# A change to a kernel

A Trainium2 kernel in raw Bass. Each change is traced through the code before it is run; then its result is given, and at the end why.

## The inputs

The reference program's inputs, by name, type and shape:

~~~text
x: float32 [6250, 128]
src: int32 [206250]
dst: int32 [206250]
edge_type_9: int32 [206250]
L0_gnn_W_msg: float32 [128, 128]
L0_gnn_b_msg: float32 [128]
L0_gnn_edge_embed: float32 [9, 128]
L0_gnn_W_ih: float32 [384, 128]
L0_gnn_W_hh: float32 [384, 128]
L0_gnn_b_ih: float32 [384]
L0_gnn_b_hh: float32 [384]
L1_gnn_fc_weight: float32 [128, 128]
L1_gnn_attn: float32 [1, 1, 128]
L1_gnn_eps: float32 [1]
~~~

## The kernel

This version passes the check below. Parts that the changes do not touch are left out, as marked.

~~~python
from contextlib import ExitStack, contextmanager
import concourse.bass as bass
from concourse import mybir
F32 = mybir.dt.float32
F16 = mybir.dt.float16
BF16 = mybir.dt.bfloat16
I32 = mybir.dt.int32
ALU = mybir.AluOpType
ACT = mybir.ActivationFunctionType
AX = mybir.AxisListType
RMAX = bass.bass_isa.ReduceOp.max
P = 128
CHUNK = 7
NC = 4
GROUP = CHUNK * NC
STEP = 4
NS = GROUP // STEP
EXPAND = 5
TURN = 6
HALF = 3
NODES = P
QUAD = 4
W = 6
CG = P // W
ROWS = CG * W
GB = ROWS // CG
BATCH = 7
RING = 2 * BATCH
CB = 3
GATHERED = 22
LN_EPS = 1e-5
LEAK = 0.2
FAR = 1.0e6
def graph_layers(nc, x, src, dst, edge_type, W_msg, b_msg, edge_embed, W_ih, W_hh, b_ih, b_hh,
                 fc_weight, attn, eps, out):
    N, D = x.shape
    E = src.shape[0]
    NT = edge_embed.shape[0]
    assert D == P and W_ih.shape == (3 * D, D)
    NG = -(-E // (P * GROUP))
    TILES = NG * GROUP
    QN = QUAD * NODES
    NQ = -(-N // QN)
    NTL = NQ * QUAD
    SPANS = -(-N // P)
    NPAD = NTL * NODES
    MAXB = NG * SPANS
    KW = -(-(MAXB + 1) // P)
    GC = NG - GATHERED
    BESIDE = GATHERED - 1
    CT = GC * GROUP
    CGN = CT // CG
    NBK = -(-CT // ROWS)
    CTX = NBK * P
    LO = P - NT
    HI = -(-N // LO)
    HW = HI * W
    PW = 3 * D + NT
    XROW = PW + 1
    WIDE = max(NPAD, NTL * D, HI * ROWS, 4 * CTX)
    assert CT == CGN * CG and CGN % 2 == 0 and BESIDE + 2 < CGN // 2 and (2 * CG) % RING == 0 and (2 * CG) % CB == 0
    assert N + P <= NPAD + 1 and HW <= 512 and PW <= 512 and NBK <= 16 and 3 * CTX <= NTL * D
    assert N * 2203 < 2 ** 24 and all(n * 2203 >> 18 == n // LO for n in range(N))
    rows = nc.dram_tensor("rows", [NPAD, 2 * D], F32).ap()
    parts = nc.dram_tensor("parts", [NPAD, 3 * D], BF16).ap()
    first_of = nc.dram_tensor("first_of", [1, P * KW], I32).ap()
    column_of = nc.dram_tensor("column_of", [1, P * KW], I32).ap()
    first_row = nc.dram_tensor("first_row", [1, P * KW], F32).ap()
    dst_rows = nc.dram_tensor("dst_rows", [P, TILES], F32).ap()
    NBT = -(-TILES // P)
    dst_row = nc.dram_tensor("dst_row", [1, NBT * P * P], F32).ap()
    x_rows = nc.dram_tensor("x_rows", [N, 3 * D], BF16).ap()
    src_rows = nc.dram_tensor("src_rows", [P, TILES], I32).ap()
    type_rows = nc.dram_tensor("type_rows", [P, TILES], F16).ap()
    dst_left = nc.dram_tensor("dst_left", [TILES, P], F32).ap()
    with ExitStack() as whole:
        def sb(name, shape, dt, ctx=whole):
            return ctx.enter_context(nc.sbuf_tensor(name, shape, dt))
        def psum(name, shape, dt, ctx):
            return ctx.enter_context(nc.psum_tensor(name, shape, dt))
        def sem(name):
            return whole.enter_context(nc.semaphore(name))
        nodes = sb("nodes", [NODES, NTL, D], F32)
        work = sb("work", [P, WIDE], F32)
        sums = sb("sums", [P, max(NPAD, 4 * CTX)], F32)
# ... lines 86 to 111 left out
        def every_body(eng):
            bodies = eng.value_load(bodies_i[0:1, 0:1], min_val=1, max_val=MAXB)
            with eng.Fori(0, bodies) as k:
                yield k
        def node_of(eng, k):
            return eng.value_load(first_of[:, bass.ds(k, 1)], min_val=0, max_val=N - 1)
        def column(eng, k):
            return eng.value_load(column_of[:, bass.ds(k, 1)], min_val=0, max_val=TILES - GROUP)
# ... lines 120 to 126 left out
        with ExitStack() as ph:
# ... lines 128 to 130 left out
            def wide(where, i):
                return where[0:ROWS, i * CTX:(i + 1) * CTX].rearrange("p (b e) -> p b e", e=P)
# ... lines 133 to 222 left out
            def in_banks(b):
                return t_ps[:, b // 4, b % 4 * ROWS:(b % 4 + 1) * ROWS]
            with nc.Block() as block:
                @block.sync
                def _(sp):
# ... lines 228 to 262 left out
                    if br:
                        sp.dma_start(dst_left[bf * ROWS:CT, :], left_f[0:br, bf, :]).then_inc(left_out, 16)
                    sp.wait_ge(dst_done, 1)
                    sp.dma_start(dst_left[CT:TILES, :].rearrange("t e -> (t e)").rearrange("(g p j) -> p g j", p=P,
                                                                                       j=GROUP),
                                 dst_t[:, CT:TILES].rearrange("p (g j) -> p g j", j=GROUP)).then_inc(left_out, 16)
                    sp.dma_start(dst_rows, dst_t[:]).then_inc(dst_out, 16)
                    sp.dma_start(src_rows, src_i[:]).then_inc(dst_out, 16)
# ... lines 271 to 311 left out
                def _(act):
# ... lines 313 to 326 left out
                    def copy_table(j):
                        act.wait_ge(turned, j + 1)
                        whole_banks = NBK // 4
                        rest = NBK % 4 * ROWS
                        if rest:
                            act.copy(tab[:, j, whole_banks * 4 * ROWS:NBK * ROWS], t_ps[:, whole_banks, 0:rest])
                        act.copy(tab[:, j, 0:whole_banks * 4 * ROWS].rearrange("p (b c) -> p b c", b=whole_banks),
                                 t_ps[:, 0:whole_banks, 0:4 * ROWS]).then_inc(turned_out, 1)
                    def cut_high(i):
                        b0, b1 = half_b[i]
                        act.wait_ge(stage_in[i], 16 * (1 + (i == 1 and xr > 0)))
                        act.copy(x_parts[0:LO, b0:b1, 0:D], stage[0:LO, b0:b1, :]).then_inc(hi_cut, 1)
                    def cut_mid(i):
                        b0, b1 = half_b[i]
                        act.wait_ge(rest_cut, i + 1)
                        act.copy(x_parts[0:LO, b0:b1, D:2 * D], stage[0:LO, b0:b1, :]).then_inc(mid_cut, 1)
# ... lines 343 to 354 left out
                def _(pe):
                    def turn(what):
                        for b in range(NBK):
                            t = pe.transpose(in_banks(b), what[:, b, :], ident[0:ROWS, 0:ROWS])
                        t.then_inc(turned, 1)
# ... lines 360 to 365 left out
                    pe.matmul(small_ps[0:ROWS, 0:NBK], head_of[0:ROWS, :, :].rearrange("p g t -> p (g t)"),
                              base_f[0:ROWS, :], start=True, stop=True).then_inc(head_summed, 1)
                    pe.matmul(small_ps[0:1, 128:128 + NBK * GB], ones[0:ROWS, :],
                              heads[0:ROWS, :, :].rearrange("p b g -> p (b g)"), start=True, stop=True
# ... lines 370 to 385 left out
                def _(dve):
# ... lines 387 to 401 left out
                    dve.tensor_copy(row_f[:, 0:1], row_i[:, 0:1])
                    dve.tensor_scalar(row_i[:, 1:2], row_i[:, 0:1], 43.0, None, ALU.mult).then_inc(coding, 1)
                    dve.wait_ge(coding, 1)
                    dve.tensor_single_scalar(row_i[:, 1:2], row_i[:, 1:2], 8, ALU.arith_shift_right
# ... lines 406 to 421 left out
                    dve.tensor_tensor(heads[0:ROWS, :, :],
                                      base_f[0:ROWS, :].unsqueeze(2).to_broadcast([ROWS, NBK, GB]),
                                      head_of[0:ROWS, :, 0].unsqueeze(1).to_broadcast([ROWS, NBK, GB]), ALU.mult
                                      ).then_inc(base_done, 1)
                    dve.tensor_scalar(scaled_i, src_w, 2203.0, None, ALU.mult).then_inc(coding, 1)
                    dve.wait_ge(coding, 4)
                    dve.tensor_single_scalar(high_i, scaled_i, 18, ALU.arith_shift_right).then_inc(coding, 1)
# ... lines 429 to 444 left out
                    dve.tensor_tensor(away, near, from_head[0:ROWS, :].unsqueeze(2).to_broadcast(shape), ALU.add
                                      ).then_inc(coding, 1)
                    dve.tensor_scalar(good, near, float(W), None, ALU.is_lt).then_inc(coding, 1)
                    dve.wait_ge(coding, 9)
                    dve.scalar_tensor_tensor(out=good, in0=near, scalar=0.0, in1=good, op0=ALU.is_ge, op1=ALU.mult
# ... lines 450 to 478 left out
                    dve.tensor_reduce(ext[:, NG:2 * NG], dst_t[:].rearrange("p (g j) -> p g j", j=GROUP),
                                      AX.X, ALU.max).then_inc(ext_done, 1)
                    dve.tensor_reduce(ext[:, 0:NG], dst_t[:].rearrange("p (g j) -> p g j", j=GROUP),
                                      AX.X, ALU.min).then_inc(ext_done, 1)
# ... lines 483 to 490 left out
                    dve.wait_ge(ext_done, 4)
                    dve.tensor_scalar(ext[:, 0:NG], ext[:, 0:NG], -1.0, None, ALU.mult).then_inc(ext_done, 1)
                    for i, (b0, b1) in enumerate(half_b):
                        dve.wait_ge(mid_cut, i + 1)
# ... lines 495 to 500 left out
                    dve.wait_ge(ext_reduced, 1)
                    dve.tensor_scalar(low[:], ext_all[:, 0:NG], -1.0, None, ALU.mult).then_inc(prep, 1)
                    dve.tensor_tensor(span_f[:], ext_all[:, NG:2 * NG], ext_all[:, 0:NG], ALU.add).then_inc(prep, 1)
                    dve.wait_ge(prep, 4)
# ... lines 505 to 507 left out
                    dve.wait_ge(prep, 6)
                    dve.tensor_scalar(nwin[:], win_i[:], 1.0, None, ALU.add).then_inc(prep, 1)
                    dve.wait_ge(prep, 7)
                    dve.tensor_tensor_scan(upto[:], unit[:], nwin[:], 0.0, ALU.mult, ALU.add).then_inc(prep, 1)
# ... lines 512 to 539 left out
                    dve.tensor_tensor(of_k[:, 2, :], k_f[:], of_k[:, 2, :], ALU.subtract).then_inc(prep, 1)
                    dve.tensor_scalar(of_k[:, 1, :], of_k[:, 1, :], low[:, 0:1], None, ALU.add).then_inc(prep, 1)
                    dve.wait_ge(prep, 19)
                    dve.scalar_tensor_tensor(out=first_k[:], in0=of_k[:, 2, :], scalar=float(P), in1=of_k[:, 1, :],
# ... lines 544 to 546 left out
                    dve.wait_ge(prep, 20)
                    dve.tensor_scalar(first_k[:], first_k[:], float(N - 1), None, ALU.min).then_inc(tables_done, 1)
                    dve.wait_ge(tables_done, 2)
                    dve.tensor_copy(first_ki[:], first_k[:]).then_inc(prep, 1)
# ... lines 551 to 553 left out
        with layer0 as ph:
# ... lines 555 to 583 left out
            added = sem("added0")
            body_added = sem("body_added")
# ... lines 586 to 590 left out
            idx_in = [sem(f"idx_in0_{c}") for c in range(NC)]
            gathered = [sem(f"gathered0_{c}") for c in range(NC)]
            dl_done = sem("dl_done0")
            hot_done = sem("hot_done0")
            summed = sem("summed0")
            drained = sem("drained")
            ft, fr = N // NODES, N % NODES
            PAIRS = CGN // 2
            POST, BLOCKS = 5, 2
            TILE_AT = {5 + 36 * n // GROUP: n for n in range(GROUP)}
            HOT_AT = {1 + 10 * c: c for c in range(NC)}
            POST_AT, ADD_AT = 2, 2 * CG - RING
            assert max(TILE_AT) < 2 * CG and len(TILE_AT) == GROUP
            @contextmanager
            def every_left(eng):
                trips = eng.value_load(trips_i[0:1, 0:1], min_val=1, max_val=2 * MAXB)
                with eng.Fori(0, trips) as k:
                    yield k
            @contextmanager
            def every_rest(eng):
                trips = eng.value_load(rest_i[0:1, 0:1], min_val=1, max_val=2 * MAXB)
                with eng.Fori(0, trips) as k:
                    yield k
            with nc.Block() as block:
                @block.sync
                def _(sp):
# ... lines 617 to 619 left out
                    with every_left(sp) as k:
# ... lines 621 to 630 left out
                        for c in range(NC):
                            sp.wait_ge(summed, NC * k + c + 1)
                            sp.sem_inc(body_begun, 1)
                            sp.dma_start(idx[:, c, :], src_rows[:, bass.ds(col + c * CHUNK, CHUNK)]
# ... lines 635 to 661 left out
                def _(dve):
                    def columns_of(g, h):
                        dve.tensor_copy(now[:, h, :, :], tab[:, :, bass.ds(CG * g, CG)]).then_inc(now_done, 1)
                    def add_group(g, at):
                        dve.wait_ge(posted, g + 3)
                        dve.wait_ge(added, 2 * g + 2)
                        dve.tensor_tensor(sums[:, bass.ds(at, P)], sums[:, bass.ds(at, P)], out_ps[:, 0:P], ALU.add
                                          ).then_inc(added, 1)
                        dve.tensor_tensor(counts[:, bass.ds(at, P)], counts[:, bass.ds(at, P)],
                                          out_ps[0:NT, P:2 * P], ALU.add).then_inc(added, 1)
                    def place_of(g, h):
                        dve.tensor_scalar(place[0:ROWS, h, :], iota_f[0:ROWS, :],
                                          column_no[0:ROWS, :, :].rearrange("p b g -> p (b g)")[:, bass.ds(g, 1)],
                                          None, ALU.is_equal).then_inc(place_done, 1)
                    def base_of(g):
                        return dve.value_load(base_i[:].rearrange("o b g -> o (b g)")[:, bass.ds(g, 1)],
                                              min_val=0, max_val=N - 1)
                    def begin_body(j, now_at):
                        dve.wait_ge(body_in, 64 * j + 64)
                        dve.wait_ge(hot_done, NC * j + 1)
                        dve.tensor_scalar(dl[:], dst_now[:], first_now[:], None, ALU.subtract).then_inc(dl_done, 1)
                        dve.sem_inc(body_begun, 1)
                        dve.reg_mov(now_at, dve.value_load(at_now[0:1, 0:1], min_val=0, max_val=N - 1))
                    def make_hot(j, c):
                        if c == 0:
                            dve.wait_ge(dl_done, j + 1)
                        dve.wait_ge(summed, NC * j + c + NC - 1)
                        dve.tensor_tensor(
                            got[:, c, :, 3 * D:PW],
                            type_now[:, c * CHUNK:(c + 1) * CHUNK].unsqueeze(2).to_broadcast([P, CHUNK, NT]),
                            iota_f[:, 0:NT].unsqueeze(1).to_broadcast([P, CHUNK, NT]), ALU.is_equal)
                        dve.tensor_tensor(
                            hot[:, c % 2, :, :],
                            iota_f[:].unsqueeze(1).to_broadcast([P, CHUNK, P]),
                            dl[:, c * CHUNK:(c + 1) * CHUNK].unsqueeze(2).to_broadcast([P, CHUNK, P]),
                            ALU.is_equal).then_inc(hot_done, 1)
                        if c == NC - 1:
                            dve.wait_ge(hot_done, NC * j + NC + 1)
                            dve.sem_inc(body_taken, 1)
                    def add_body(j, at, groups):
                        dve.wait_ge(body_posted, j + 3)
                        dve.wait_ge(added, 2 * groups + 2)
                        dve.wait_ge(body_added, 2 * j + 4)
                        dve.tensor_tensor(sums[:, bass.ds(at, P)], sums[:, bass.ds(at, P)], body_ps[:, 0:P], ALU.add
                                          ).then_inc(body_added, 1)
                        dve.tensor_tensor(counts[:, bass.ds(at, P)], counts[:, bass.ds(at, P)],
                                          body_ps[0:NT, P:2 * P], ALU.add).then_inc(body_added, 1)
                    body_at, last_at = dve.alloc_register("body_at"), dve.alloc_register("last_at")
                    dve.reg_mov(body_at, 0)
                    dve.reg_mov(last_at, 0)
                    def make_pair(k, first, beside):
                        for h in range(2):
                            g = 2 * k + h
                            dve.wait_ge(now_done, g + 1)
                            if not (first and h == 0):
                                dve.sem_inc(at_begun, 1)
                            at = None if first else base_of(g - 2)
                            for t in range(CG):
                                n, s = 2 * CG * k + CG * h + t, (CG * h + t) % RING
                                if beside and CG * h + t == 0:
                                    begin_body(k - 1, body_at)
                                if beside and CG * h + t in HOT_AT:
                                    make_hot(k - 1, HOT_AT[CG * h + t])
                                if beside and CG * h + t == ADD_AT:
                                    add_body(k - 2, dve.snap(last_at, min_val=0, max_val=N - 1), 2 * k - 1)
                                    dve.reg_mov(last_at, body_at)
                                if t % BATCH == 0:
                                    if not first or CG * h + t >= RING:
                                        dve.wait_ge(counted, n - BATCH)
                                    dve.tensor_tensor(
                                        left[:, s:s + BATCH, LO:P],
                                        now[:, h, 2, t:t + BATCH].unsqueeze(2).to_broadcast([P, BATCH, NT]),
                                        iota_f[:, 0:NT].unsqueeze(1).to_broadcast([P, BATCH, NT]), ALU.is_equal)
                                dve.tensor_scalar(left[:, s, 0:LO], iota_h[:, 0:LO], now[:, h, 0, t:t + 1], None,
                                                  ALU.is_equal)
                                dve.tensor_scalar(right[:, s, :], codes_f[:], now[:, h, 1, t:t + 1], None,
                                                  ALU.is_equal).then_inc(made, 1)
                                if t == 2 * BATCH - 1:
                                    if not (first and h == 0):
                                        dve.wait_ge(made, CG * g)
                                    columns_of(g + 1, 1 - h)
                            if not first:
                                add_group(g - 2, at)
                            if not (first and h == 0):
                                place_of(g - 1, 1 - h)
                    dve.sem_inc(added, 2)
                    dve.sem_inc(body_added, 2)
                    dve.sem_inc(body_taken, 1)
                    dve.sem_inc(hot_done, 1)
                    dve.memset(body_s[:], 0.0).then_inc(zeroed0, 1)
                    columns_of(0, 0)
                    make_pair(0, True, False)
                    dve.wait_ge(zeroed0, 3)
                    with dve.Fori(1, BESIDE + 1) as k:
                        make_pair(k, False, True)
                    with dve.Fori(BESIDE + 1, PAIRS) as k:
                        make_pair(k, False, False)
                    add_group(CGN - 2, base_of(CGN - 2))
                    place_of(CGN - 1, 1)
                    add_group(CGN - 1, base_of(CGN - 1))
                    add_body(BESIDE - 1, dve.snap(last_at, min_val=0, max_val=N - 1), CGN)
                    with every_rest(dve) as k:
                        j = k + BESIDE
                        begin_body(j, body_at)
                        for c in range(NC):
                            make_hot(j, c)
                        add_body(j, dve.snap(body_at, min_val=0, max_val=N - 1), CGN)
                @block.scalar
                def _(act):
                    def copy_sums(g, h):
                        act.wait_ge(applied, g + 1)
                        act.wait_ge(posted, g + 1)
                        act.copy(turned_s[0:ROWS, h, :], span_ps[0:ROWS, h, 0:PW]).then_inc(s_copied, 1)
                    def drain(j):
                        act.wait_ge(summed, NC * j + NC + NC)
                        act.wait_ge(body_posted, j + 2)
                        act.copy(body_s[:], sum_ps[:, 0:PW]).then_inc(drained, 1)
                    def copy_pair(k, first, beside):
                        for h in range(2):
                            g = 2 * k + h
                            for t in range(CG):
                                n = 2 * CG * k + CG * h + t
                                act.wait_ge(counted, n + 1)
                                if t == 0 and not first:
                                    act.wait_ge(applied, g - 1)
                                act.copy(cols_sb[:, h, :, t * W:(t + 1) * W],
                                         c_ps[:, (CG * h + t) % CB, 0:HW].rearrange("p (h d) -> p h d", d=W)
                                         ).then_inc(c_copied, 1)
                                if t == BLOCKS and not first:
                                    copy_sums(g - 2, h)
                    act.sem_inc(s_copied, 2)
                    act.sem_inc(drained, 1)
                    copy_pair(0, True, False)
                    with act.Fori(1, BESIDE + 1) as k:
                        copy_pair(k, False, True)
                        drain(k - 1)
                    with act.Fori(BESIDE + 1, PAIRS) as k:
                        copy_pair(k, False, False)
                    copy_sums(CGN - 2, 0)
                    copy_sums(CGN - 1, 1)
                    with every_rest(act) as k:
                        j = k + BESIDE
                        drain(j)
                @block.tensor
                def _(pe):
                    def apply(g, h, b0, b1):
                        for b in range(b0, b1):
                            mm = pe.matmul(span_ps[0:ROWS, h, 0:PW], cols_sb[:, h, b, :], x_parts[:, b, 0:PW],
                                           start=(b == 0), stop=(b == HI - 1))
                            if b == HI - 1:
                                mm.then_inc(applied, 1)
                    def ready(g):
                        pe.wait_ge(c_copied, CG * g + CG)
                        pe.wait_ge(s_copied, g + 1)
                    def post(g, h):
                        pe.wait_ge(s_copied, g + 3)
                        pe.wait_ge(place_done, g + 1)
                        pe.wait_ge(added, 2 * g + 2)
                        for i in range(3):
                            pe.matmul(out_ps[:, 0:P], turned_s[0:ROWS, h, i * D:(i + 1) * D], place[0:ROWS, h, :],
                                      start=(i == 0), stop=(i == 2))
                        pe.matmul(out_ps[0:NT, P:2 * P], turned_s[0:ROWS, h, 3 * D:PW], place[0:ROWS, h, :],
                                  start=True, stop=True).then_inc(posted, 1)
                    def sum_tile(j, n):
                        c, i = n // CHUNK, n % CHUNK
                        if i == 0:
                            pe.wait_ge(gathered[c], 16 * CHUNK * j + 16 * CHUNK)
                            pe.wait_ge(hot_done, NC * j + c + 2)
                        if n == 0:
                            pe.wait_ge(drained, j + 1)
                        mm = pe.matmul(sum_ps[:, 0:PW], hot[:, c % 2, i, :], got[:, c, i, 0:PW],
                                       start=(n == 0), stop=(n == GROUP - 1))
                        if i == CHUNK - 1:
                            mm.then_inc(summed, 1)
                    def post_body(j):
                        pe.wait_ge(drained, j + 2)
                        pe.wait_ge(body_added, 2 * j + 4)
                        for i in range(3):
                            pe.matmul(body_ps[:, 0:P], body_s[:, i * D:(i + 1) * D], ident[:],
                                      start=(i == 0), stop=(i == 2))
                        pe.matmul(body_ps[0:NT, P:2 * P], body_s[:, 3 * D:PW], ident[:],
                                  start=True, stop=True).then_inc(body_posted, 1)
                    def count_pair(k, first, beside):
                        steps = CG - BLOCKS
                        for h in range(2):
                            g = 2 * k + h
                            for t in range(CG):
                                n, s = 2 * CG * k + CG * h + t, (CG * h + t) % RING
                                pe.wait_ge(made, n + 1)
                                if not first or CG * h + t >= CB:
                                    pe.wait_ge(c_copied, n - CB + 1)
                                pe.matmul(c_ps[:, (CG * h + t) % CB, 0:HW], left[:, s, :], right[:, s, :],
                                          start=True, stop=True).then_inc(counted, 1)
                                if t >= BLOCKS and not (first and h == 0):
                                    if t == BLOCKS:
                                        ready(g - 1)
                                    apply(g - 1, 1 - h, HI * (t - BLOCKS) // steps, HI * (t - BLOCKS + 1) // steps)
                                if t == POST and not first:
                                    post(g - 2, h)
                                if beside and CG * h + t == POST_AT:
                                    post_body(k - 2)
                                if beside and CG * h + t in TILE_AT:
                                    sum_tile(k - 1, TILE_AT[CG * h + t])
                    pe.sem_inc(posted, 2)
                    pe.sem_inc(summed, NC)
                    pe.sem_inc(body_posted, 1)
                    count_pair(0, True, False)
                    pe.wait_ge(zeroed0, 3)
                    with pe.Fori(1, BESIDE + 1) as k:
                        count_pair(k, False, True)
                    with pe.Fori(BESIDE + 1, PAIRS) as k:
                        count_pair(k, False, False)
                    ready(CGN - 1)
                    apply(CGN - 1, 1, 0, HI)
                    post(CGN - 2, 0)
                    post(CGN - 1, 1)
                    post_body(BESIDE - 1)
                    with every_rest(pe) as k:
                        for n in range(GROUP):
                            sum_tile(k + BESIDE, n)
                        post_body(k + BESIDE)
        with ExitStack() as ph:
# ... lines 884 to 911 left out
            def cols_of(q):
                return slice(q * QN, (q + 1) * QN)
            with nc.Block() as block:
                @block.tensor
                def _(pe):
                    def turn_y(q):
                        pe.wait_ge(y_done, 4 * q + 8)
                        pe.wait_ge(y_copied, q + 1)
                        if q < 2:
                            pe.wait_ge(xt_copied, NQ + 2)
                        for i in range(QUAD):
                            tile = q * QUAD + i
                            pe.matmul(deg_ps[:, tile:tile + 1], counts[:, tile * NODES:(tile + 1) * NODES],
                                      ones[0:NT, :], start=True, stop=True)
                            t = pe.transpose(turn_ps[:, q % 2, i * NODES:(i + 1) * NODES],
                                             work[:, tile * NODES:(tile + 1) * NODES], ident[:])
                        t.then_inc(y_turned, 1)
# ... lines 929 to 936 left out
                    for q in range(NQ):
# ... lines 938 to 947 left out
                        pe.wait_ge(msg_copied, q + 2)
                        pe.matmul(r_ps[:, 0:QN], wT[:, 2, :], msg[:], start=False, stop=True).then_inc(gates, 1)
                        pe.matmul(i_ps[:, 0:QN], wT[:, 4, :], msg[:], start=True, stop=True).then_inc(gates, 1)
                        pe.matmul(z_ps[:, 0:QN], wT[:, 3, :], msg[:], start=False, stop=True).then_inc(gates, 1)
                        if q:
                            turn_y(q - 1)
# ... lines 954 to 956 left out
                    def copy_y(q):
                        act.wait_ge(y_turned, q + 1)
                        act.copy(nodes[:, q * QUAD:(q + 1) * QUAD, :],
                                 turn_ps[:, q % 2, :].rearrange("p (i f) -> p i f", f=D)).then_inc(y_copied, 1)
# ... lines 961 to 984 left out
                def _(dve):
                    def stats_of(q):
                        dve.wait_ge(y_copied, q + 3)
                        if q:
                            dve.wait_ge(aggr_done, QUAD * q)
                        for i in range(QUAD):
                            dve.bn_stats(stats[:, i, :], nodes[:, q * QUAD + i, :]).then_inc(stats_done, 1)
                        for i in range(QUAD):
                            dve.wait_ge(stats_done, QUAD * q + i + 1)
                            dve.bn_aggr(moments[:, q * QUAD + i, :], stats[:, i, :]).then_inc(aggr_done, 1)
# ... lines 995 to 1017 left out
                    dve.wait_ge(aggr_done, NTL)
                    dve.tensor_scalar(rstd[:], moments[:, :, 1], LN_EPS, None, ALU.add).then_inc(spread, 1)
                    dve.tensor_scalar(rdeg[:], deg_ps[:, 0:NTL], 1.0, None, ALU.max).then_inc(stats_done, 1)
                    dve.wait_ge(stats_done, NTL + 1)
                    dve.reciprocal(rdeg[:], rdeg[:])
                    dve.wait_ge(spread, 2)
                    dve.reciprocal(rstd[:], rstd[:])
        def each_quad(eng, quad):
            if NQ > 1:
                with eng.Fori(0, NQ // 2) as h:
                    for b in range(2):
                        quad(h, b)
            if NQ % 2:
                quad(NQ // 2, 0)
# ... lines 1032 to 1110 left out
                    def copy_quad(h, b):
                        q = h * 2 + b
                        act.wait_ge(f_turned, q + 1)
                        act.wait_ge(p_done, q + 1)
                        act.copy(f_s[:, b, :], f_ps[:, b, 0:QN]).then_inc(f_copied, 1)
                        act.wait_ge(p_done, q + 3)
                        act.copy(proj[:, bass.ds(q * QUAD, QUAD), :], p_ps[:, b, :, :])
                        act.wait_ge(parts_out[b], 16 * h + 16)
                        act.copy(split[:, b, :, 0, :], p_ps[:, b, :, :]).then_inc(p_copied, 1)
                    each_quad(act, copy_quad)
                @block.gpsimd
                def _(pool):
                    pool.wait_ge(d_copied, 1 + (last_m > 0))
                    pool.dma_start(dst_row[:, 0:full_b * P * P].rearrange("o (b p e) -> p (o b) e", p=P, e=P),
                                   d_row[:, 0:full_b, :]).then_inc(d_out, 16)
                    if last_m:
                        pool.dma_start(dst_row[:, full_b * P * P:full_b * P * P + last_m * P]
                                       .rearrange("o (p e) -> (o p) e", e=P), d_row[0:last_m, full_b, :]
                                       ).then_inc(d_out, 16)
                    pool.wait_ge(d_out, 16 * (1 + (last_m > 0)))
# ... lines 1131 to 1135 left out
                    def store_quad(h, b):
                        q = h * 2 + b
                        t = bass.ds(q * QUAD, QUAD)
                        sp.wait_ge(normed, QUAD * q + QUAD)
                        sp.dma_start(rows_q[:, t, D:2 * D], nodes[:, t, :]).then_inc(feat_out, 16)
                        sp.wait_ge(p_copied, q + 3)
                        sp.dma_start(rows_q[:, t, 0:D], proj[:, t, :]).then_inc(proj_out, 16)
                        sp.wait_ge(cut, 3 * q + 3)
                        sp.dma_start(parts_q[:, t, :, :], split[:, b, :, :, :]).then_inc(parts_out[b], 16)
# ... lines 1145 to 1149 left out
        with ExitStack() as ph:
# ... lines 1151 to 1198 left out
            LATE = 2
            with nc.Block() as block:
                @block.sync
                def _(sp):
                    def load_first(k):
                        sp.dma_start(first_t[:], first_row[:, bass.ds(k, 1)].to_broadcast([P, 1])).then_inc(first_in, 16)
                    def load_dst(c, col):
                        sp.dma_start(dst_b[:, c, :],
                                     dst_row[:, bass.ds(col * P + c * STEP * P, STEP * P)].to_broadcast([P, STEP * P])
                                     ).then_inc(dst_in[c], 16)
                    def load_idx(c, col):
                        sp.dma_start(idx1[:, c, :], src_rows[:, bass.ds(col + c * STEP, STEP)]).then_inc(idx_in[c], 16)
                    def load_window(h, at):
                        sp.dma_start(win[:, h, :, :].rearrange("p s f -> p (s f)"), parts[bass.ds(at, P), :]
                                     ).then_inc(win_in[h], 16)
# ... lines 1214 to 1221 left out
                    with every_body(sp) as k:
# ... lines 1223 to 1233 left out
                        for c in range(NS):
                            if c in (0, HALF + 1):
                                sp.wait_ge(er_done, NS * k + (HALF if c == 0 else NS) + 1)
                                sp.sem_inc(body_begun, 1)
                                load_window(c > 0, at_next)
# ... lines 1239 to 1254 left out
                def _(pool):
                    with every_body(pool) as k:
                        for c in range(NS):
                            pool.wait_ge(idx_in[c], 16 * k + 16)
                            pool.sem_inc(chunk_begun, 1)
                            pool.wait_ge(summed, NS * k + c + 1)
                            pool.sem_inc(chunk_begun, 1)
                            for i in range(STEP):
                                pool.indirect_dma_start(
                                    got[:, c, i, :], None, rows,
                                    bass.IndirectOffsetOnAxis(ap=idx1[:, c, i:i + 1], axis=0)
                                ).then_inc(gathered[c], 16)
                @block.vector
                def _(dve):
                    def weigh(c, n):
                        dve.wait_ge(w_done, n + 3)
                        for i in range(STEP):
                            at = c * STEP + i
                            m = dve.tensor_scalar(whot[:, c, i, :], iota_f[:], dl[:, at:at + 1], w_s[:, c, i:i + 1],
                                                  ALU.is_equal, ALU.mult)
                        m.then_inc(whot_done, 1)
                    def er_of(c):
                        return er_ps[:, c, :].rearrange("p (i f) -> p i f", f=D)
                    def larger(c, n):
                        dve.wait_ge(leaked, n + 2)
                        dve.tensor_tensor(l_s[:], r_s[:], er_of(c), ALU.max).then_inc(l_done, 1)
                    def score(c, n):
                        dve.wait_ge(l_done, n + 3)
                        for i in range(STEP):
                            mm = dve.tensor_tensor_reduce(l_s[:, i, :], l_s[:, i, :], a_all[:], 1.0, 0.0,
                                                          ALU.mult, ALU.add, e_s[:, c, i:i + 1])
                        mm.then_inc(e_done, 1)
                    def gated(c, n):
                        dve.wait_ge(gate_done, n + 2)
                        dve.wait_ge(e_done, n + 2)
                        dve.tensor_tensor(eg_s[:, c, :], e_s[:, c, :], gate_s[:, c, :], ALU.mult
                                          ).then_inc(eg_done, 1)
                    def add_body(at, k):
                        dve.wait_ge(summed, NS * k + NS)
                        dve.tensor_tensor(sums[:, bass.ds(at, P)], sums[:, bass.ds(at, P)],
                                          sum_ps[:, 0:P], ALU.add).then_inc(added, 1)
# ... lines 1296 to 1354 left out
                    def match(c, k):
                        m = NS * k + c
                        act.wait_ge(dst_in[c], 16 * k + 16)
                        act.wait_ge(less_done, k + 1)
                        act.wait_ge(hot_done, m + 1)
                        act.activation(apart1[:], dst_b[:, c, :], ACT.Abs, bias=less[:]).then_inc(apart_done, 1)
                        act.wait_ge(apart_done, m + 1)
                        act.wait_ge(er_done, m - TURN + 1)
                        act.activation(hot_t[:, c, :], apart1[:], ACT.Relu, scale=-1.0, bias=one1[:]
                                       ).then_inc(hot_done, 1)
                    def weight(c, n):
                        act.wait_ge(eg_done, n + 2)
                        act.activation(w_s[:, c, :], eg_s[:, c, :], ACT.Sigmoid).then_inc(w_done, 1)
                    def offset(k):
                        act.wait_ge(first_in, 16 * k + 16)
                        act.wait_ge(apart_done, NS * k)
                        act.activation(less[:], first_t[:], ACT.Identity, scale=-1.0, bias=pos[:]).then_inc(less_done, 1)
# ... lines 1372 to 1399 left out
                    def expand(c, k):
                        m = NS * k + c
                        if c in (0, HALF):
                            pe.wait_ge(win_in[c > 0], 16 * k + 16)
                        pe.wait_ge(hot_done, m + 2)
                        for i in range(STEP):
                            for part in range(3):
                                mm = pe.matmul(er_ps[:, c, i * D:(i + 1) * D], hot_t[:, c, i * P:(i + 1) * P],
                                               win[:, int(c >= HALF), part, :], start=(part == 0), stop=(part == 2))
                        mm.then_inc(er_done, 1)
                    def sum_rows(c, n):
                        pe.wait_ge(whot_done, n + 3)
                        for i in range(STEP):
                            mm = pe.matmul(sum_ps[:, 0:P], got[:, c, i, D:2 * D], whot[:, c, i, :],
                                           start=(c == 0 and i == 0), stop=(c == NS - 1 and i == STEP - 1))
                        mm.then_inc(summed, 1)
# ... lines 1416 to 1435 left out
        with ExitStack() as ph:
# ... lines 1437 to 1444 left out
            S = 2 + 2 * QUAD
            HERE = NTL * 3 // 4 // QUAD * QUAD + QUAD if NQ > 4 else NTL
            def normalise(eng, tiles, done):
                for t in tiles:
                    eng.tensor_scalar(nodes[:, t, :], nodes[:, t, :], moments[:, t, 0:1], rstd[:, t:t + 1],
                                      ALU.subtract, ALU.mult).then_inc(done, 1)
            with nc.Block() as block:
                @block.tensor
                def _(pe):
                    for q in range(NQ):
                        if q >= 2:
                            pe.wait_ge(steps, S * (q - 2) + 2)
                        for i in range(QUAD):
                            tile = q * QUAD + i
                            t = pe.transpose(m_ps[:, q % 2, i, :], sums[:, tile * NODES:(tile + 1) * NODES], ident[:])
                        t.then_inc(m_turned, 1)
                @block.scalar
                def _(act):
                    act.wait_ge(spread, 1)
                    act.activation(rstd[:], rstd[:], ACT.Sqrt).then_inc(spread, 1)
                @block.vector
                def _(dve):
# ... lines 1467 to 1483 left out
                    dve.wait_ge(steps, S * NQ + 1)
                    dve.tensor_scalar(rstd[:], moments[:, :, 1], LN_EPS, None, ALU.add).then_inc(spread, 1)
                    dve.wait_ge(spread, 2)
                    dve.reciprocal(rstd[:], rstd[:]).then_inc(spread, 1)
# ... lines 1488 to 1491 left out
                def _(pool):
                    pool.wait_ge(spread, 4)
                    normalise(pool, range(HERE, NTL), finished_pool)
# ... lines 1495 to 1515 left out
_INS = ['x', 'src', 'dst', 'edge_type_9', 'L0_gnn_W_msg', 'L0_gnn_b_msg', 'L0_gnn_edge_embed', 'L0_gnn_W_ih',
        'L0_gnn_W_hh', 'L0_gnn_b_ih', 'L0_gnn_b_hh', 'L1_gnn_fc_weight', 'L1_gnn_attn', 'L1_gnn_eps']
def kernel(**inputs):
# ... lines 1519 to 1524 left out
    for name in _INS:
        a = _np.ascontiguousarray(inputs[name])
        arrays[f"in_{name}_dram"] = a
        args.append(nc.dram_tensor(f"in_{name}_dram", a.shape, _mybir.dt.from_np(a.dtype), kind="ExternalInput").ap())
    out = nc.dram_tensor("out_0_dram", inputs['x'].shape, _mybir.dt.float32, kind="ExternalOutput").ap()
# ... lines 1530 to 1533 left out
~~~

## The check

Each version is built for the chip and then run in the instruction-level simulator with its race detector on. The run must end, and the outputs must be finite and agree with the reference within bounds. A version can fail by a data race, a semaphore race, a deadlock, NaN or inf, wrong values, a read of memory that it has not written, or a refusal by the build. The simulator fills memory that was never written with NaN and refuses most reads of bytes that still belong to an earlier tile.

## Change 1, to the kernel above

~~~diff
--- before.py
+++ after.py
@@ -27,7 +27,9 @@
 BATCH = 7
 RING = 2 * BATCH
 CB = 3
-GATHERED = 22
+GATHERED = 19
+ROUND = 4
+PER_ROUND = 3
 LN_EPS = 1e-5
 LEAK = 0.2
 FAR = 1.0e6
@@ -58,7 +60,7 @@
     PW = 3 * D + NT
     XROW = PW + 1
     WIDE = max(NPAD, NTL * D, HI * ROWS, 4 * CTX)
-    assert CT == CGN * CG and CGN % 2 == 0 and BESIDE + 2 < CGN // 2 and (2 * CG) % RING == 0 and (2 * CG) % CB == 0
+    assert CT == CGN * CG and CGN % 2 == 0 and BESIDE % PER_ROUND == 0 and (2 * CG) % RING == 0 and (2 * CG) % CB == 0
     assert N + P <= NPAD + 1 and HW <= 512 and PW <= 512 and NBK <= 16 and 3 * CTX <= NTL * D
     assert N * 2203 < 2 ** 24 and all(n * 2203 >> 18 == n // LO for n in range(N))
     rows = nc.dram_tensor("rows", [NPAD, 2 * D], F32).ap()
@@ -597,10 +599,16 @@
             ft, fr = N // NODES, N % NODES
             PAIRS = CGN // 2
             POST, BLOCKS = 5, 2
-            TILE_AT = {5 + 36 * n // GROUP: n for n in range(GROUP)}
-            HOT_AT = {1 + 10 * c: c for c in range(NC)}
-            POST_AT, ADD_AT = 2, 2 * CG - RING
-            assert max(TILE_AT) < 2 * CG and len(TILE_AT) == GROUP
+            ROUNDS = BESIDE // PER_ROUND
+            SPACE = 2 * CG * ROUND // PER_ROUND
+            TILE_AT = {SPACE * u + 5 + (SPACE - 6) * n // GROUP: (u, n) for u in range(PER_ROUND) for n in range(GROUP)}
+            HOT_AT = {SPACE * u + 1 + SPACE // NC * c: (u, c) for u in range(PER_ROUND) for c in range(NC)}
+            BEGIN_AT = {SPACE * u: u for u in range(PER_ROUND)}
+            POST_AT = {SPACE * u + 2: u - 1 for u in range(PER_ROUND)}
+            ADD_AT = {SPACE * u + SPACE // 2: u - 1 for u in range(PER_ROUND)}
+            DRAIN_AT = {SPACE * u + SPACE - 1: u for u in range(PER_ROUND)}
+            assert len(TILE_AT) == GROUP * PER_ROUND and max(TILE_AT) < 2 * CG * ROUND
+            assert 1 + ROUNDS * ROUND <= PAIRS and 2 * CG * ROUND == SPACE * PER_ROUND
             @contextmanager
             def every_left(eng):
                 trips = eng.value_load(trips_i[0:1, 0:1], min_val=1, max_val=2 * MAXB)
@@ -709,7 +717,7 @@
                     body_at, last_at = dve.alloc_register("body_at"), dve.alloc_register("last_at")
                     dve.reg_mov(body_at, 0)
                     dve.reg_mov(last_at, 0)
-                    def make_pair(k, first, beside):
+                    def make_pair(k, first, p=None, r=None):
                         for h in range(2):
                             g = 2 * k + h
                             dve.wait_ge(now_done, g + 1)
@@ -718,12 +726,15 @@
                             at = None if first else base_of(g - 2)
                             for t in range(CG):
                                 n, s = 2 * CG * k + CG * h + t, (CG * h + t) % RING
-                                if beside and CG * h + t == 0:
-                                    begin_body(k - 1, body_at)
-                                if beside and CG * h + t in HOT_AT:
-                                    make_hot(k - 1, HOT_AT[CG * h + t])
-                                if beside and CG * h + t == ADD_AT:
-                                    add_body(k - 2, dve.snap(last_at, min_val=0, max_val=N - 1), 2 * k - 1)
+                                at_round = None if p is None else 2 * CG * p + CG * h + t
+                                if at_round in BEGIN_AT:
+                                    begin_body(PER_ROUND * r + BEGIN_AT[at_round], body_at)
+                                if at_round in HOT_AT:
+                                    u, c = HOT_AT[at_round]
+                                    make_hot(PER_ROUND * r + u, c)
+                                if at_round in ADD_AT:
+                                    add_body(PER_ROUND * r + ADD_AT[at_round],
+                                             dve.snap(last_at, min_val=0, max_val=N - 1), g - 2)
                                     dve.reg_mov(last_at, body_at)
                                 if t % BATCH == 0:
                                     if not first or CG * h + t >= RING:
@@ -750,12 +761,13 @@
                     dve.sem_inc(hot_done, 1)
                     dve.memset(body_s[:], 0.0).then_inc(zeroed0, 1)
                     columns_of(0, 0)
-                    make_pair(0, True, False)
+                    make_pair(0, True)
                     dve.wait_ge(zeroed0, 3)
-                    with dve.Fori(1, BESIDE + 1) as k:
-                        make_pair(k, False, True)
-                    with dve.Fori(BESIDE + 1, PAIRS) as k:
-                        make_pair(k, False, False)
+                    with dve.Fori(0, ROUNDS) as r:
+                        for p in range(ROUND):
+                            make_pair(ROUND * r + p + 1, False, p, r)
+                    with dve.Fori(ROUNDS * ROUND + 1, PAIRS) as k:
+                        make_pair(k, False)
                     add_group(CGN - 2, base_of(CGN - 2))
                     place_of(CGN - 1, 1)
                     add_group(CGN - 1, base_of(CGN - 1))
@@ -776,7 +788,7 @@
                         act.wait_ge(summed, NC * j + NC + NC)
                         act.wait_ge(body_posted, j + 2)
                         act.copy(body_s[:], sum_ps[:, 0:PW]).then_inc(drained, 1)
-                    def copy_pair(k, first, beside):
+                    def copy_pair(k, first, p=None, r=None):
                         for h in range(2):
                             g = 2 * k + h
                             for t in range(CG):
@@ -789,14 +801,17 @@
                                          ).then_inc(c_copied, 1)
                                 if t == BLOCKS and not first:
                                     copy_sums(g - 2, h)
+                                at_round = None if p is None else 2 * CG * p + CG * h + t
+                                if at_round in DRAIN_AT:
+                                    drain(PER_ROUND * r + DRAIN_AT[at_round])
                     act.sem_inc(s_copied, 2)
                     act.sem_inc(drained, 1)
-                    copy_pair(0, True, False)
-                    with act.Fori(1, BESIDE + 1) as k:
-                        copy_pair(k, False, True)
-                        drain(k - 1)
-                    with act.Fori(BESIDE + 1, PAIRS) as k:
-                        copy_pair(k, False, False)
+                    copy_pair(0, True)
+                    with act.Fori(0, ROUNDS) as r:
+                        for p in range(ROUND):
+                            copy_pair(ROUND * r + p + 1, False, p, r)
+                    with act.Fori(ROUNDS * ROUND + 1, PAIRS) as k:
+                        copy_pair(k, False)
                     copy_sums(CGN - 2, 0)
                     copy_sums(CGN - 1, 1)
                     with every_rest(act) as k:
@@ -841,7 +856,7 @@
                                       start=(i == 0), stop=(i == 2))
                         pe.matmul(body_ps[0:NT, P:2 * P], body_s[:, 3 * D:PW], ident[:],
                                   start=True, stop=True).then_inc(body_posted, 1)
-                    def count_pair(k, first, beside):
+                    def count_pair(k, first, p=None, r=None):
                         steps = CG - BLOCKS
                         for h in range(2):
                             g = 2 * k + h
@@ -858,19 +873,22 @@
                                     apply(g - 1, 1 - h, HI * (t - BLOCKS) // steps, HI * (t - BLOCKS + 1) // steps)
                                 if t == POST and not first:
                                     post(g - 2, h)
-                                if beside and CG * h + t == POST_AT:
-                                    post_body(k - 2)
-                                if beside and CG * h + t in TILE_AT:
-                                    sum_tile(k - 1, TILE_AT[CG * h + t])
+                                at_round = None if p is None else 2 * CG * p + CG * h + t
+                                if at_round in POST_AT:
+                                    post_body(PER_ROUND * r + POST_AT[at_round])
+                                if at_round in TILE_AT:
+                                    u, i = TILE_AT[at_round]
+                                    sum_tile(PER_ROUND * r + u, i)
                     pe.sem_inc(posted, 2)
                     pe.sem_inc(summed, NC)
                     pe.sem_inc(body_posted, 1)
-                    count_pair(0, True, False)
+                    count_pair(0, True)
                     pe.wait_ge(zeroed0, 3)
-                    with pe.Fori(1, BESIDE + 1) as k:
-                        count_pair(k, False, True)
-                    with pe.Fori(BESIDE + 1, PAIRS) as k:
-                        count_pair(k, False, False)
+                    with pe.Fori(0, ROUNDS) as r:
+                        for p in range(ROUND):
+                            count_pair(ROUND * r + p + 1, False, p, r)
+                    with pe.Fori(ROUNDS * ROUND + 1, PAIRS) as k:
+                        count_pair(k, False)
                     ready(CGN - 1)
                     apply(CGN - 1, 1, 0, HI)
                     post(CGN - 2, 0)
~~~

### Trace

1. The diff in order.
 - Constants: `GATHERED` 22→19, new `ROUND = 4`, `PER_ROUND = 3`. These change `GC`, `CT`, `CGN`, `NBK`, `CTX` and `BESIDE`.
 - Assert: `BESIDE + 2 < CGN // 2` becomes `BESIDE % PER_ROUND == 0`.
 - Tables: `TILE_AT`, `HOT_AT`, `BEGIN_AT`, `POST_AT`, `ADD_AT`, `DRAIN_AT` are keyed by the position in a round of four pairs.
 - Vector: `make_pair` takes `p, r`; begin, hot and add move; the third argument of `add_body` becomes `g - 2`.
 - Scalar: `drain` moves into `copy_pair`.
 - Tensor: `post_body` and `sum_tile` move.
 - All three: loops over `ROUNDS`, then single pairs. Buffers and semaphores keep their names.

2. Numbers. `CG` = 21, `BESIDE` = 18, `ROUNDS` = 6, and `SPACE` = 168//3 = 56. Begin is at 0, 56, 112; hot at 1, 15, 29, 43 plus 56u; post at 2, 58, 114; add at 28, 84, 140; drain at 55, 111, 167. Tiles are at 56u + 5 + 50n//28, from 5 to 53. The factor 50/28 exceeds 1, so there are 84 distinct keys, the largest 165 < 168. For p = None, `None in HOT_AT` is simply false.

3. Do the size asserts hold? The old one needs 28(NG−22) = 21·CGN, so NG−22 = 3m, CGN = 4m and PAIRS = 2m ≥ 24. Now NG−19 = 3(m+1), CGN = 4m+4 and PAIRS ≥ 26. The new bound 1 + 24 ≤ PAIRS holds. `NBK <= 16` and `3 * CTX <= NTL * D` depend on E and N. `CT` grows by 84 columns, so `NBK` grows by at most one. The partial-bank branch `if rest:` and the tail `if br:` handle either remainder. The space total cannot be formed.

4. Does the last `columns_of(g + 1, 1 - h)` read past the table? At g = CGN−1 it reads columns CT to CT+20, while the table is copied to NBK·126. With CT = 84(m+1), the tail is 0, 42 or 84 columns; a zero tail happens only for m+1 divisible by 3. The width and fill of `tab` are left out. This stays unresolved, not a finding.

5. Hot tiles against sums. Chunk starts n = 0, 7, 14, 21 fall at 5, 17, 30, 42, while hots come at 1, 15, 29, 43. Does tensor at 42 block on a hot that vector makes at 43? Tensor waits `hot_done` ≥ 4J+5. Vector makes tile 42 first, needing only `counted` through 35 at position 42, then runs `make_hot(J, 3)`, which waits `summed` ≥ 4J+6, meaning chunk 1, finished at position 28. Vector needs nothing from tensor beyond 42, so the stall ends. At u = 1, 2 the tensor positions are 98 (t = 14) and 154 (h = 1, t = 7); each vector ring wait is again for seven tiles back.

6. Slot reuse. `make_hot(J, 1)` at 15 waits `summed` ≥ 4J+4, which is all of body J−1, whose last tile is at −3. `make_hot(J, 0)` needs chunk 2 of J−1, at 40−56 = −16. Chunk 2 reuses `hot` slot 0 after chunk 0 at 15. The type columns of `got[:, c]` are freed by the same waits. Closed by `dve.wait_ge(summed, NC * j + c + NC - 1)`.

7. Drain. `drain(0)` comes after scalar copies tile 55. It waits `summed` ≥ 8, reached at tensor 53, and `body_posted` ≥ 2, reached by `post_body(-1)` at 2. Both precede count 55 on tensor, so no cycle. `sum_tile(1, 0)` at 61 waits `drained` ≥ 2, so `sum_ps` is not restarted under the read. `body_s` is rewritten only after the previous post. For J = 17 the drain is at 167 of r = 5, after tile 165.

8. Post and add. J = −1: `drained` starts at 1 and `body_added` at 2, which meets both waits; `zeroed0` orders the memset. `add_body(-1, ...)` at 28 waits `body_posted` ≥ 2 and raises `body_added` to 4. `post_body(0)` at 58 waits `drained` ≥ 2 and `body_added` ≥ 4: both met. `add_body(0)` at 84 waits `body_posted` ≥ 3. Middle, r = 3, u = 1: `post_body(9)` waits `drained` ≥ 11 and `body_added` ≥ 22, from adds −1 to 8: 2 + 20. The tail calls `post_body(17)` and `add_body(17)`: nothing skipped or repeated.

9. Is `g - 2` right in `add_body`? In half g, add_groups 0 to g−3 have been issued, so `added` reaches 2 + 2(g−2), exactly the wait. At position 28 this equals the old `2 * k - 1`. At 84 (h = 0, t = 0) and 140 (h = 0, t = 14) it follows the half. A constant `2k−1` would have stalled there.

10. `add_body` at 140 is followed by `add_group` after t = 20, both on `sums`, with no `body_added` wait between. Could it read stale bytes? The Trainium skill's Vector page says program order alone does not make a read-after-write safe, but that a semaphore or one intervening Vector op removed the staleness measured. Two tensor_scalars per tile and one batch comparison, 15 instructions, stand between. The same gap exists after position 28. How the detector treats that distance is not shown; a small doubt remains.

11. Addresses. `begin_body` sets `body_at` for J at 56u; `add_body(J−1)` at 56u + 28 uses `last_at`, then moves `body_at` into it. First use is 0 with a zero body. At the end `last_at` is body 17's. `dve.snap` is taken afresh each time, after the last rewrite.

12. Bank collisions. `post_body` now sits at h = 0, t = 16 and h = 1, t = 9, where vector may be reading `out_ps` in `add_group`. The PSUM page makes any same-bank, same-quadrant overlap of two engines an error. The allocations are left out. In the before version, though, `add_body` at 28 reads `body_ps` while `post` at 26 writes `out_ps`, with no wait ordering them; that version passes the same detector, which points to separate banks. `sum_ps` is read only under `summed` and rewritten under `drained`.

13. Body inputs: `body_in` 64j+64, `hot_done` 4j+1 and `body_taken` are still met once per body in ascending order. `begin_body(J)` at 56u follows the last hot of J−1 at 56u−13 and its `hot_done` wait covers that hot, so `dl` is free. The rest loop begins at body 18; the lines forming `rest_i` are left out, but `BESIDE` keeps its name. The loop body holds four pairs and so more loaded registers; the printed lines do not settle that limit.

14. Weighing. No printed count disagrees and no wait cycle appears. The riskiest new access is `post_body`/`add_body` at shifted places, closed by `pe.wait_ge(drained, j + 2)` and `dve.wait_ge(body_posted, j + 3)`. Left over are unseen space, register count and the table tail. The forecast is a pass.

Verdict before the run: it passes the check (chance of passing: 77 in 100).

### Result

The version failed with a data race.

~~~text
RaceCondition: Single-core race (core 0)
READ(sums) without proper synchronization with prior op WRITE(sums) which is DVE instruction #246, but this READ is only synchronized with DVE instructions through #245.
Prior Instruction I-899 : DVE TensorTensor out=[dt.float32@sums_set:R[DVE_tmp_902][[6656, 128], [1, 128]]] in=[dt.float32@sums_set:R[DVE_tmp_902][[6656, 128], [1, 128]], dt.float32@body_ps_set:[[512, 128], [1, 128]]] op=AluOpType.add  update:S[body_added]++1
Current Instruction I-959 : DVE TensorTensor out=[dt.float32@sums_set:R[DVE_tmp_962][[6656, 128], [1, 128]]] in=[dt.float32@sums_set:R[DVE_tmp_962][[6656, 128], [1, 128]], dt.float32@out_ps_set:[[512, 128], [1, 128]]] op=AluOpType.add  update:S[added0]++1
~~~

## Trying a fix

Step 10 found it: `add_body` is WRITE #246 (I-899), `add_group` the READ (I-959), synchronized only through #245. The old final `hot_done` wait at 31 covered it; moving it to 43 and 155 leaves 28 and 140 open. Each half containing an add needs a `body_added` wait before `add_group`.

~~~diff
--- before.py
+++ after.py
@@ -752,4 +752,7 @@
                                         dve.wait_ge(made, CG * g)
                                     columns_of(g + 1, 1 - h)
+                            for pos, u in ADD_AT.items():
+                                if p is not None and pos // CG == 2 * p + h:
+                                    dve.wait_ge(body_added, 2 * (PER_ROUND * r + u) + 6)
                             if not first:
                                 add_group(g - 2, at)
~~~

`body_added` starts at 2 and gains two per body, so after body j it is 2j + 6. Positions 28, 84 and 140 select halves 1, 4 and 6, each after its own `add_body`. The wait covers `sums` and `counts`, counts only increments already issued, and cannot deadlock. Later reads are ordered through it. The unseen table tail at the last `columns_of` and other faults hidden behind the stop remain the risk. Chance of passing: 85 in 100.

The patched version passed the check.

The run confirms that the wait closes the reported gap and that the check finds no second fault behind it; it was not run on a chip. The patch cures the fault and keeps the change. "Each half containing an add needs a `body_added` wait" is too wide: after 84, the hot at 99 already waits on a later `hot_done`, so that wait is spare. The wait at 140 was not tested alone. It gives up only issuing `add_group` before the body additions complete.

## Why change 1 failed

The rule: within one Block, a read after a write needs a wait or an explicit drain that covers the write, even on one engine. Before the change `dve.wait_ge(hot_done, NC * j + NC + 1)` protected these lines without naming `sums`: it waits for an instruction issued after the add at 28 and before the half's end at 41. On a chip harm is unlikely: the Trainium skill's Vector page reports that one intervening Vector op removed the measured staleness, and 34 stand between. That was not run.

The trace in hindsight. Step 10 asked the right question about 140 and noted no `body_added` wait, then let it go as a small doubt on intervening instructions. Its "The same gap exists after position 28" is true of the new schedule, but the old schedule was never traced for a wait in that gap. Step 5 even placed the c = 3 hot at 43 without listing the wait that moved with it.

The count of 15 for 140 omits the two comparisons of the hot at 141 and the `counts` addition: 18. The one-intervening-op observation concerns silicon; it does not establish what the race detector accepts.

Step 12 inferred separate banks from a passing run, which is weaker than the allocation lines. Step 14 took `post_body`/`add_body` for the riskiest access; the open pair was `add_body` against `add_group` on `sums`, which neither wait quoted there orders.

To carry over. When a schedule of interleaved work is re-spaced, list for each read-modify-write of a shared buffer which wait covered the previous writer on the same engine, including waits inside other helpers, and check that it still falls between the two.
